# A change to a kernel

A Trainium2 kernel in raw Bass. Each change is traced through the code before it is run; then its result is given, and at the end why.

## The inputs

From the reference program:

~~~python
kernel_name = 'mk_gps_d2_gnn_r16_a4d18e'
~~~

The reference program's inputs, by name, type and shape:

~~~text
x: float32 [3125, 256]
src: int32 [50000]
dst: int32 [50000]
edge_attr_384: float32 [50000, 384]
L0_gnn_Wq: float32 [256, 256]
L0_gnn_bq: float32 [256]
L0_gnn_Wk: float32 [256, 256]
L0_gnn_bk: float32 [256]
L0_gnn_Wv: float32 [256, 256]
L0_gnn_bv: float32 [256]
L0_gnn_Wskip: float32 [256, 256]
L0_gnn_bskip: float32 [256]
L0_gnn_Wgate: float32 [1, 768]
L0_gnn_bgate: float32 [1]
L0_gnn_ln_w: float32 [256]
L0_gnn_ln_b: float32 [256]
L0_gnn_prelu_a: float32 []
L0_mix_Wqkv: float32 [256, 768]
L0_mix_Wproj: float32 [256, 256]
L0_mix_bproj: float32 [256]
L0_mix_ln_g: float32 [256]
L0_mix_ln_b: float32 [256]
L0_mix_Wg1: float32 [256, 64]
L0_mix_bg1: float32 [64]
L0_mix_Wg2: float32 [64, 256]
L0_mix_bg2: float32 [256]
L0_ffn_Wr: float32 [256, 8]
L0_ffn_br: float32 [8]
L0_ffn_W1: float32 [8, 256, 256]
L0_ffn_b1: float32 [8, 256]
L0_ffn_g1: float32 [8, 256]
L0_ffn_be1: float32 [8, 256]
L0_ffn_m1: float32 [8, 256]
L0_ffn_v1: float32 [8, 256]
L0_ffn_W2: float32 [8, 256, 256]
L0_ffn_b2: float32 [8, 256]
L0_ffn_g2: float32 [8, 256]
L0_ffn_be2: float32 [8, 256]
L0_ffn_m2: float32 [8, 256]
L0_ffn_v2: float32 [8, 256]
L0_ffn_Wo: float32 [8, 256, 256]
L0_ffn_bo: float32 [8, 256]
L1_gnn_W_edge: float32 [256, 384]
L1_gnn_b_edge: float32 [256]
L1_gnn_W_node: float32 [256, 256]
L1_gnn_b_node: float32 [256]
L1_gnn_base_weight: float32 [256, 256]
L1_gnn_spline_weight: float32 [256, 256, 7]
L1_gnn_spline_scaler: float32 [256, 256]
L1_mix_w_qkv: float32 [768, 256, 5]
L1_mix_bn_gamma: float32 [768]
L1_mix_bn_beta: float32 [768]
L1_mix_w_dw: float32 [768, 1, 5]
L1_mix_w_pw: float32 [768, 32, 1]
L1_mix_w_res: float32 [256, 512, 1]
L1_mix_b_res: float32 [256]
L1_ffn_W1: float32 [256, 1024]
L1_ffn_b1: float32 [1024]
L1_ffn_Wg: float32 [1024, 8]
L1_ffn_bg: float32 [8]
L1_ffn_Wd: float32 [8, 1024, 256]
L1_ffn_bd: float32 [8, 256]
~~~

## The kernel

This version passes the check below. Parts that the changes do not touch are left out, as marked.

~~~python
from contextlib import ExitStack
import numpy as np
import concourse.bass as bass
from concourse import mybir
from concourse.alu_op_type import AluOpType as ALU
F32 = mybir.dt.float32
I32 = mybir.dt.int32
I16 = mybir.dt.int16
BF16 = mybir.dt.bfloat16
F32R = mybir.dt.float32r
ACT = mybir.ActivationFunctionType
AX = mybir.AxisListType
P = 128
N = 3125
NT = -(-N // P)
NP = NT * P
F = 256
FT = F // P
U = 5
TU = NT // U
# ... lines 21 to 38 left out
RING = 8
FRONTS = 4
FIRST, HIDE, SECOND, THIRD = TU, TU, NT // FRONTS, TU
FOLD = FIRST + HIDE + SECOND
MIXED = FOLD + 1 + THIRD
FEWEST = {UN: 2, RING: MIXED + 2}
assert SECOND * FRONTS + 1 == NT
STEPS = -(-(NT * -(-ET // G) + 2 * RING) // P) * P
assert STEPS % RING == 0 and STEPS <= NP * 2
HEADS = 4
# ... lines 49 to 61 left out
MT = MC // P
# ... lines 63 to 65 left out
        self.eng, self.sem, self.n, self.base = eng, sem, 0, 0
# ... lines 67 to 86 left out
    def sem(self, name):
        return self.ctx.enter_context(self.nc.semaphore(f"{self.name}_{name}"))
# ... lines 89 to 107 left out
def front(nc, a, m, banks):
    R = ET // ROW_TILES
# ... lines 110 to 112 left out
    with Stage(nc, "front") as st:
# ... lines 114 to 116 left out
        early = m.area[0:R, 0:STEPS // 2].bitcast(BF16)
# ... lines 118 to 143 left out
        before = st.sb("before", [R, R])
# ... lines 145 to 149 left out
        pairs, edges, nodes, ends_loaded, loaded = (st.sem(x) for x in ("pairs", "edges", "nodes", "ends_loaded", "loaded"))
        x_in = [st.sem(f"x_in{n}") for n in range(TU)]
        filled, made, numbered, halved, named = (st.sem(x) for x in ("filled", "made", "numbered", "halved", "named"))
        own, counted, added, begun, listed, worded, steps_kept = (
            st.sem(x) for x in ("own", "counted", "added", "begun", "listed", "worded", "steps_kept"))
        var_ready, std_ready, rows_ready, turned, copied = (
            st.sem(x) for x in ("var_ready", "std_ready", "rows_ready", "turned", "copied"))
        opened, seeded, product, biased, made_v, kept_v = (
            st.sem(x) for x in ("opened", "seeded", "product", "biased", "made_v", "kept_v"))
# ... lines 159 to 162 left out
        def bank(i):
# ... lines 164 to 169 left out
        with nc.Block() as whole:
# ... lines 171 to 276 left out
            def _(act):
# ... lines 278 to 280 left out
                def seed(t):
                    nc.scalar.activation(bank_v(t), b[:, 2], ACT.Copy).then_inc(seeded, 1)
                def columns(t):
                    act.wait_ge(turned, t + 1)
                    nc.scalar.activation(m.xT[:, :, t * P:(t + 1) * P], bank_x(t).rearrange("p (f n) -> p f n", f=FT), ACT.Copy).then_inc(copied, 1)
                def keep_v(t):
# ... lines 287 to 289 left out
                    nc.scalar.activation(qv[:, t % U, F:2 * F], bank_v(t), ACT.Copy).then_inc(kept_v, 1)
                root(0)
                act.wait_ge(loaded, 32 * KINDS)
                act.wait_ge(opened, 1)
# ... lines 294 to 306 left out
            def _(dve):
# ... lines 308 to 321 left out
                def bias(t):
# ... lines 323 to 325 left out
                    nc.vector.tensor_tensor(qv[:, t % U, 0:F], bank(2 * t), b[:, 0], ALU.add).then_inc(biased, 1)
                    dve.wait_ge(product, 2 * t + 2)
                    nc.vector.tensor_tensor(keys[:, t], bank(2 * t + 1), b[:, 1], ALU.add).then_inc(biased, 1)
                moments(0)
                dve.wait_ge(pairs, 16)
# ... lines 331 to 355 left out
                def compare(first, to):
                    dve.wait_ge(numbered, 1)
                    nc.vector.tensor_scalar(to, number, first, None, ALU.is_ge).then_inc(begun, 1)
                def rounds():
# ... lines 360 to 406 left out
def last_round(eng, m, many=UN):
    at = 3 if many == RING else 1
    return eng.value_load(m.rounds[0:1, at:at + 1], min_val=FEWEST[many] - 1, max_val=STEPS // many - 1)
# ... lines 410 to 415 stand in the diff
        k = flat[:, 0:SLOTS * F].rearrange("p (t f) -> p t f", f=F)
# ... lines 417 to 420 left out
        spare = m.area[:, 0:UN * G * P + 2 * G * F + G * 2 * F]
# ... lines 422 to 428 left out
        CH = U * P
# ... lines 430 to 451 left out
        mivec_loaded, b1_summed, gained, hidden, scaled, gelu, turned, hT_kept, chunked, seen_gelu, seen_sig = (
# ... lines 453 to 458 stand in the diff
        def numbers(u):
# ... lines 460 to 462 left out
        with nc.Block() as block:
            @block.sync
            def _(sp):
# ... lines 466 to 468 left out
                sp.dma_start(wv, a["mix_wv"]).then_inc(w_loaded, 16)
# ... lines 470 to 476 stand in the diff
                            sp.wait_ge(gathered[u * G + g], r * 16 + 16)
# ... lines 478 to 480 left out
                        else:
# ... lines 482 to 491 stand in the diff
                act.sem_inc(kT_kept, FT)
                act.sem_inc(ekv_kept, 1)
                def sources(r, u):
# ... lines 495 to 497 left out
                    nc.scalar.activation(ix[:, u * G:(u + 1) * G], m.src[:, bass.ds(i, G)], ACT.Copy).then_inc(index, 1)
                def take_tile(t):
                    act.wait_ge(front_made, t + 1)
                    nc.scalar.activation(x_tile[:, 0], kT[:, :, bass.ds(t * P, P)], ACT.Copy).then_inc(tiled, 1)
                    nc.scalar.activation(x_tile[:, 1], m.xT[:, :, bass.ds(t * P, P)], ACT.Copy).then_inc(tiled, 1)
                def keep_front(t, k):
                    act.wait_ge(front_made, t + 2)
                    act.wait_ge(back_made, t + (EKV, 0, 0, 1)[k])
                    nc.scalar.activation(ekv[k % EKV], banks[6][:], ACT.Copy).then_inc(ekv_kept, 1)
# ... lines 507 to 511 left out
                def take_chunk(n):
                    act.wait_ge(hidden, n + 1)
                    nc.scalar.activation(x_chunk, m.xT[:, :, bass.ds(n * CH, CH)], ACT.Copy).then_inc(chunked, 1)
# ... lines 515 to 517 left out
                def keep_hidden(n):
                    act.wait_ge(turned, n + 1)
                    nc.scalar.activation(hT[:, bass.ds(n * CH, 3 * P)], banks[7][0:GH, 0:3 * P], ACT.Copy).then_inc(hT_kept, 1)
                    nc.scalar.activation(hT[:, bass.ds(n * CH + 3 * P, CH - 3 * P)], banks[6][0:GH, 0:CH - 3 * P], ACT.Copy).then_inc(hT_kept, 1)
                def open_gate(n, j):
                    i = n * 4 + j
                    act.wait_ge(gated, i + 1)
                    act.wait_ge(mixed, i + 1)
# ... lines 526 to 528 left out
                nc.scalar.activation(k[0:P // 2, NT:SLOTS], k[0:P // 2, 1:NT], ACT.Copy).then_inc(k_spread, 1)
                act.wait_ge(spread_in, 1)
                nc.scalar.activation(m.twice[:], m.twice[:], ACT.Sqrt).then_inc(spread_root, 1)
                with act.Fori(0, FIRST) as n:
                    for u in range(RING):
                        sources(n + 1, u)
                        if u % 2:
                            j = u // 2
                            act.wait_ge(product, n * 4 + (j + 1))
                            nc.scalar.activation(kT[:, j % 2, bass.ds((n * 2 + j // 2) * CW, CW)], banks[6 + j % 2][:, 0:CW], ACT.Copy).then_inc(kT_kept, 1)
# ... lines 539 to 563 left out
                for f in range(FT):
                    act.wait_ge(folded, f + 1)
                    nc.scalar.activation(wqc[:, f], banks[6][:, f * F:(f + 1) * F], ACT.Copy).then_inc(wq_kept, 1)
                with act.Fori(0, THIRD) as n:
                    for u in range(RING):
                        sources(n + (FOLD + 2), u)
                        if u % 2:
                            open_gate(n, u // 2)
# ... lines 572 to 577 stand in the diff
                    for u in range(RING):
                        pool.wait_ge(index, r * RING + (u + 1))
# ... lines 580 to 587 left out
            def _(pe):
# ... lines 589 to 633 left out
                def turn(n):
# ... lines 635 to 638 left out
                    tr.then_inc(turned, 1)
# ... lines 640 to 646 left out
                def products(n, j):
# ... lines 648 to 653 left out
                    pe.wait_ge(mixed, i + 1)
# ... lines 655 to 668 left out
                def carry(words):
                    for x, word in zip(carried, words[RING:]):
                        pe.reg_mov(x, word)
                last = last_round(pe, m, RING)
# ... lines 673 to 723 left out
                with pe.Fori(0, THIRD) as n:
# ... lines 725 to 729 left out
                    carry(words)
                with pe.Fori(MIXED, last) as r:
# ... lines 732 to 734 left out
                    carry(words)
                words = words_here()
                for u in range(RING):
                    keys(last, u, words[u])
# ... lines 739 to 744 stand in the diff
                dve.sem_inc(k_made, UN)
                dve.sem_inc(reduced, 2)
# ... lines 747 to 750 left out
                dve.sem_inc(mixed, 1)
# ... lines 752 to 762 left out
                def score(r, u, words, more):
# ... lines 764 to 773 left out
                    nc.vector.tensor_reduce(dot[:, u % 2], qk[:, u % 2].rearrange("p (g h d) -> p g h d", g=G, h=HEADS),
                                            AX.X, ALU.add).then_inc(reduced, 1)
# ... lines 776 to 782 left out
                last = last_round(dve, m, RING)
# ... lines 784 to 786 left out
                def carry(words):
# ... lines 788 to 796 left out
                def peak(n, j):
                    c, hf = j % 2, j // 2
                    dve.wait_ge(kT_kept, n * 4 + (j + 3))
                    nc.vector.tensor_reduce(tops[:, c, bass.ds(n * 2 + hf, 1)], kT[:, c, bass.ds(n * CH + hf * CW, SHORT if hf else CW)],
                                            AX.X, ALU.max).then_inc(own, 1)
                def widen(n):
                    dve.wait_ge(hidden, n + 2)
                    h = hid.rearrange("p (u g) -> p u g", u=U)
                    nc.vector.tensor_tensor(h, banks[6][:, 0:U * GH].rearrange("p (u g) -> p u g", u=U),
                                            m.twice[:, bass.ds(n * U, U)].unsqueeze(2).to_broadcast([P, U, GH]), ALU.mult).then_inc(scaled, 1)
                def shift_hidden(n):
                    h = hid.rearrange("p (u g) -> p u g", u=U)
                    dve.wait_ge(scaled, n * 2 + 1)
                    nc.vector.tensor_tensor(h, h, b1.unsqueeze(1).to_broadcast([P, U, GH]), ALU.add).then_inc(scaled, 1)
                def mix(n, j):
# ... lines 812 to 814 left out
                    nc.vector.tensor_tensor(m.mixed[:, bass.ds(n, 1), c, hf * CW:(hf + 1) * CW], banks[7][:, 0:CW].unsqueeze(1), gate.unsqueeze(1),
                                            ALU.mult).then_inc(mixed, 1)
# ... lines 817 to 828 left out
                nc.vector.tensor_reduce(top[:], tops, AX.X, ALU.max, negate=True).then_inc(shift, 1)
# ... lines 830 to 884 left out
def largest_scores(nc, a, m, banks):
    TR = ROW_TILES
    R = ET // TR
    ROW = TR * P
    with Stage(nc, "largest") as st:
        odd = m.sums[:, NT:SLOTS].rearrange("p t f -> p (t f)")
        S, wide, W = (odd[:, j * HEADS * ROW:(j + 1) * HEADS * ROW].rearrange("p (h e) -> p h e", h=HEADS) for j in range(3))
        S, V, W = S[0:R], wide[0:R], W[0:R]
# ... lines 893 to 896 left out
        downs = st.sb("downs", [R, 1])
        tails = st.sb("tails", [R, 2, HEADS])
        low = st.sb("low", [R, 2, 1])
        scan_in = st.sb("scan_in", [HEADS, 2, R])
        carried = st.sb("carried", [HEADS, R + 1])
# ... lines 902 to 907 stand in the diff
                for j, x in enumerate(("dst_scan", "before_scan", "after_scan")):
# ... lines 909 to 911 left out
            def _(pool):
                nc.gpsimd.memset(m.sums[:, 0:NT], 0.0)
# ... lines 914 to 933 stand in the diff
                        tr = nc.tensor.transpose(banks[b][:, h * R:(h + 1) * R], W[:, h, b * P:(b + 1) * P], m.ident[0:R, 0:R])
# ... lines 935 to 940 stand in the diff
                                         banks[b][:, 0:HEADS * R].rearrange("p (h r) -> p r h", h=HEADS), ACT.Copy)
            @block.vector
            def _(dve):
                c = Chain(dve, own)
                dve.wait_ge(loaded, 48)
                for j in range(2):
                    c(nc.vector.tensor_tensor(bound[:, j], dst[:, 0], dst[:, j + 1], ALU.not_equal))
                    c(nc.vector.tensor_scalar(bound[:, j], bound[:, j], -BIG, None, ALU.mult))
                    c(nc.vector.tensor_reduce(low[:, j], bound[:, j], AX.X, ALU.min))
# ... lines 950 to 954 left out
                def scan(out, by, seen, first, back):
                    step = slice(None, None, -1) if back else slice(None)
                    for h in range(HEADS):
                        c(nc.vector.tensor_tensor_scan(out[:, h, step], by[:, step], seen[:, h, step],
                                                       -BIG if first is None else first[:, h:h + 1], ALU.add, ALU.max))
                for j, (seen, out) in enumerate(((S, V), (V, W))):
# ... lines 961 to 963 left out
                    c(nc.vector.tensor_copy(tails[:, 0], W[:, :, edge]))
# ... lines 965 to 971 stand in the diff
                    c(nc.vector.tensor_tensor_scan(out_c, scan_in[:, 1, step], scan_in[:, 0, step], -BIG, ALU.add, ALU.max))
# ... lines 973 to 981 stand in the diff
def unordered_scores(nc, a, m, st, S, wide):
    R, _, ROW = S.shape
    node_of = st.sb("node_of", [P, NT])
    to = st.sb("to", [P, ROW], I32)
# ... lines 986 to 993 left out
        st.sem(x) for x in ("named", "rows_kept", "arrived", "used", "maxed", "stored", "own2", "indexed", "taken", "gathers"))
    gathered = st.gather_sem("gathered")
    rows_begun = st.sem("rows_begun")
    with nc.Block() as block:
        @block.sync
        def _(sp):
            with sp.If(sp.value_load(m.unsorted[0:1, 0:1], min_val=0, max_val=1) > 0):
                sp.dma_start(m.d_rows, S[:].rearrange("r h e -> r (h e)")).then_inc(kept, 16)
                sp.wait_ge(kept, 16)
                with sp.Fori(0, R) as r:
                    sp.wait_ge(used, r + 1)
                    sp.dma_start(row.rearrange("p h e -> p (h e)"),
                                 m.d_rows[bass.ds(r, 1), :].to_broadcast([P, HEADS * ROW])).then_inc(arrived, 16)
                    sp.dma_start(to[:], a["dst_scan"][bass.ds(r, 1), :].to_broadcast([P, ROW])).then_inc(arrived, 16)
# ... lines 1008 to 1025 left out
        def _(dve):
            with dve.If(dve.value_load(m.unsorted[0:1, 0:1], min_val=0, max_val=1) > 0):
# ... lines 1028 to 1033 left out
                with dve.Fori(0, R) as r:
                    dve.wait_ge(arrived, r * 32 + 32)
                    nc.vector.tensor_copy(mask[:, 0], to[:]).then_inc(own, 1)
                    dve.wait_ge(own, r * (4 * NT + 1) + (start + 1))
                    dve.sem_inc(rows_begun, 1)
                    with dve.Fori(0, NT) as t:
# ... lines 1040 to 1043 left out
                        nc.vector.tensor_tensor(wide[:], row, mask[:, 1].unsqueeze(1).to_broadcast([P, HEADS, ROW]), ALU.add).then_inc(own, 1)
                        dve.wait_ge(own, done + 2)
                        nc.vector.tensor_reduce(row_best[:], wide[:], AX.X, ALU.max).then_inc(own, 1)
                        dve.wait_ge(own, done + 3)
                        b = best[:, bass.ds(t, 1), :]
                        nc.vector.tensor_tensor(b, b, row_best[:].unsqueeze(1), ALU.max).then_inc(own, 1)
# ... lines 1050 to 1053 left out
                with dve.Fori(0, ET) as j:
                    dve.wait_ge(gathered, j * 16 + 16)
                    nc.vector.tensor_copy(m.probs[:, bass.ds(j, 1), :], got[:].unsqueeze(1)).then_inc(taken, 1)
# ... lines 1057 to 1063 left out
    for at, to in ((slice(0, half), slice(1, NT)), (slice(half, P), slice(0, NT - 1))):
        whole = m.sums[at, to, 0:wide]
        nc.vector.tensor_tensor(whole, whole, m.sums[at, NT:SLOTS, 0:wide], ALU.add)
def attention_sums(nc, a, m, banks):
    WIDE = F + HEADS
    with Stage(nc, "attend") as st:
# ... lines 1070 to 1076 left out
        diff, exps, free, vec_loaded = st.sem("diff"), st.sem("exps"), st.sem("free"), st.sem("vec_loaded")
        cleared, merged = st.sem("cleared"), st.sem("merged")
        arrived = [st.sem(f"arrived{u}") for u in range(RING)]
        with nc.Block() as block:
            @block.sync
            def _(sp):
                for j, x in enumerate(("gnn_bskip", "gnn_ln_w", "gnn_ln_b", "mix_bproj")):
                    sp.dma_start(m.vec[:, j], a[x]).then_inc(vec_loaded, 16)
                sp.dma_start(m.vec[:, 4:7], a["gnn_wgate"]).then_inc(vec_loaded, 16)
# ... lines 1086 to 1100 stand in the diff
                act.wait_ge(diff, 3)
                nc.scalar.activation(m.probs[:], m.probs[:], ACT.Exp, scale=float(HD) ** -0.5).then_inc(exps, 1)
# ... lines 1103 to 1119 left out
                last = last_round(act, m, RING)
# ... lines 1121 to 1142 left out
            def _(dve):
# ... lines 1144 to 1158 left out
                def keep(r, u, word):
# ... lines 1160 to 1163 left out
                    nc.vector.tensor_tensor(at, at, banks[u][:, 0:WIDE].unsqueeze(1), ALU.add).then_inc(kept, 1)
# ... lines 1165 to 1174 left out
                last = last_round(dve, m, RING)
# ... lines 1176 to 1190 left out
                dve.wait_ge(kept, last * RING + 2 * RING)
# ... lines 1192 to 1213 left out
def node_layers(nc, a, m, banks):
    CH = U * P
# ... lines 1216 to 1219 left out
    with Stage(nc, "nodes") as st:
# ... lines 1221 to 1224 left out
        wr = st.sb("wr", [P, FT, XQ])
        br = st.sb("br", [P, XQ])
        bo = st.sb("bo", [XQ, F])
# ... lines 1228 to 1245 left out
        def columns(at):
            return flat[:, at:at + U * F].rearrange("p (f n) -> p f n", f=FT)
        skip, hrow = chunk(0), chunk(U * F)
        res = chunk(steps_at)
        h1, h2 = columns(steps_at + U * F), columns(steps_at + 2 * U * F)
        bskip, ln_w, ln_b, bproj, gate_skip, gate_res, gate_both, bnode = (m.vec[:, k] for k in range(8))
        loaded, own, std_bn, scales, x_biased, own_pool = (
            st.sem(x) for x in ("loaded", "own", "std_bn", "scales", "x_biased", "own_pool"))
# ... lines 1254 to 1268 stand in the diff
                yield c, c + 1 if c + 1 < TU else None, c if 0 <= c < TU else None, c - 1 if c >= 1 else None
        def tiles(c):
# ... lines 1271 to 1275 left out
        def pairs(c):
            for k in range(3):
                n = min(2, U - 2 * k)
                yield banks[SPARE + k][:, 0:n * F].rearrange("p (t f) -> p t f", f=F), slice(2 * k, 2 * k + n), slice(c * U + 2 * k, c * U + 2 * k + n)
        with nc.Block() as block:
            @block.sync
            def _(sp):
# ... lines 1283 to 1289 stand in the diff
                        sp.dma_start(m.x[:, tiles(e)], a["x"][e * CH:(e + 1) * CH].rearrange("(t p) f -> p t f", p=P)).then_inc(x_back[e], 16)
                    if e == few:
# ... lines 1292 to 1294 left out
                for q in range(TU):
                    sp.wait_ge(h_kept, q + 1)
                    sp.dma_start(m.d_h[q * CH:(q + 1) * CH, :].rearrange("(t p) f -> p t f", p=P), h_row(q)).then_inc(h_stored, 16)
# ... lines 1298 to 1305 stand in the diff
                        sp.wait_ge(steps_known, 16)
                        for u in range(UN):
                            i = edge_tile(sp, sp.value_load(m.first[0:1, u:u + 1]))
                            sp.wait_ge(outs, ((TU - 1) * XQ + few + 2 + u // 2) * U)
                            sp.dma_start(m.conv_eT[:, u], a["edges"][:, bass.ds(i, G)]).then_inc(conv_loaded, 16)
# ... lines 1311 to 1314 left out
                for e in range(XQ):
                    sp.wait_ge(wload[e], 48)
# ... lines 1317 to 1323 stand in the diff
                sp.wait_ge(h_stored, 16 * TU)
            @block.gpsimd
            def _(pool):
                for p in range(TU):
# ... lines 1328 to 1330 left out
                    nc.gpsimd.tensor_tensor(m.x[:, tiles(p)], m.x[:, tiles(p)], bproj.unsqueeze(1).to_broadcast([P, U, F]), ALU.add).then_inc(x_biased, 1)
# ... lines 1332 to 1336 left out
                pool.wait_ge(h_made, TU - 1)
                pool.wait_ge(h_stored, 16 * (TU - 1))
                for made_no in number_windows(nc, m):
                    made_no.then_inc(numbered, 1)
            @block.tensor
            def _(pe):
                freed = []
                def take(sem, n):
                    if freed:
                        pe.wait_ge(*freed.pop())
                    freed.append((sem, n))
# ... lines 1348 to 1375 left out
                def rows_of(src, weight, sem):
                    for u in range(U):
                        for f in range(FT):
                            mm = nc.tensor.matmul(half(u), src(u, f), weight[:, f], start=f == 0, stop=f == FT - 1)
                    mm.then_inc(sem, 1)
                def turn(rows, sem):
                    for u in range(U):
                        for f in range(FT):
                            tr = nc.tensor.transpose(half(u)[:, f * P:(f + 1) * P], rows(u)[:, f * P:(f + 1) * P], m.ident[:])
                    tr.then_inc(sem, 1)
                for c, p, x, q in rounds():
                    if q == TU - 1:
# ... lines 1388 to 1390 left out
                            mm = nc.tensor.matmul(banks[u][:, 0:G * F], m.zeros[:, 0:P], m.zeros[:, 0:G * F], start=True, stop=True)
                        mm.then_inc(opened, 1)
# ... lines 1393 to 1402 stand in the diff
                            pe.wait_ge(rows_c, q + 1)
                            take(kept_c, 3 * q + 3)
# ... lines 1405 to 1413 stand in the diff
                            for u in range(U):
                                mm = nc.tensor.matmul(banks[SPARE + u // 3][0:XQ, u % 3 * P:(u % 3 + 1) * P], w[:, x * U + u], m.ident[:],
                                                      start=True, stop=True)
                            mm.then_inc(turned_w, 1)
                        if e == 5 and p is not None:
                            pe.wait_ge(rows_b, p + 1)
                            take(kept_b, 3 * p + 3)
                            turn(lambda u: skip[:, u], turned_b)
# ... lines 1422 to 1435 left out
                pe.wait_ge(conv_loaded, 16 * (2 + UN))
                for u in range(2):
                    pe.wait_ge(seeded, u + 1)
                    edge_products(nc, m, banks, u).then_inc(begun_sums, 1)
            @block.scalar
            def _(act):
                act.wait_ge(std_bn, 1)
                nc.scalar.activation(sc[:], sc[:], ACT.Sqrt).then_inc(std_bn, 1)
                def columns_of(c, sem):
                    for bank, _, t in pairs(c):
                        nc.scalar.activation(m.xT[:, :, t.start * P:t.stop * P].rearrange("p f (t n) -> p t f n", n=P),
                                             bank.rearrange("p t (f n) -> p t f n", n=P), ACT.Copy).then_inc(sem, 1)
                for c, p, x, q in rounds():
                    for e in range(XQ):
# ... lines 1450 to 1473 left out
                        if e == 5 and x is not None:
                            act.wait_ge(turned_w, 2 * x + 1)
                            for k in range(2):
                                n = min(3, U - 3 * k) * P
                                nc.scalar.activation(wT[:, 3 * k * P:3 * k * P + n], banks[SPARE + k][0:XQ, 0:n], ACT.Copy).then_inc(kept_w, 1)
# ... lines 1479 to 1484 left out
                act.wait_ge(conv_loaded, 16 * (2 + UN))
                act.wait_ge(opened, 1)
                for u in range(UN):
                    edge_bias(nc, m, banks, u).then_inc(seeded, 1)
            @block.vector
            def _(dve):
                c_ = Chain(dve, own)
                def all_of(work_of):
                    for ins in work_of:
                        ins.then_inc(own, 1)
                        c_.n += 1
                    dve.wait_ge(own, c_.n)
# ... lines 1497 to 1508 left out
                def merge(k):
                    at, to, odd = list(window_halves(U, NT))[k]
# ... lines 1511 to 1521 left out
                for c, p, x, q in rounds():
                    for e in range(XQ):
                        if e == 0:
# ... lines 1525 to 1536 left out
                            if p is not None:
# ... lines 1538 to 1540 left out
                                all_of(nc.vector.tensor_tensor(res[:, u].rearrange("p (h d) -> p h d", h=HEADS),
                                                               s[:, u, 0:F].rearrange("p (h d) -> p h d", h=HEADS),
                                                               inv[:, u].unsqueeze(2).to_broadcast([P, HEADS, HD]), ALU.mult) for u in range(U))
                                for u in range(U):
                                    c_(nc.vector.scalar_tensor_tensor(junk[:], res[:, u], 1.0, gate_res, ALU.mult, ALU.mult,
                                                                      accum_out=dots[:, 1, u:u + 1]))
                                if p == 0:
# ... lines 1548 to 1557 stand in the diff
                                nc.vector.tensor_tensor(dots[:, 0], dots[:, 0], dots[:, 1], ALU.add).then_inc(z_ready, 1)
                            if q is not None:
                                gains(2, std_c, q + 1)
                                all_of(normal(2, m.rows[:, tiles(q)], m.x[:, tiles(q)]))
                                dve.sem_inc(rows_c, 1)
                        if e == 2 and p is not None:
                            c_(nc.vector.tensor_tensor(skip, skip, res, ALU.subtract))
                            dve.wait_ge(gate_ready, p + 1)
# ... lines 1566 to 1574 stand in the diff
                            all_of(nc.vector.scalar_tensor_tensor(res[:, u], res[:, u], mv[:, 0, u, 0:1], ln_w, ALU.subtract, ALU.mult) for u in range(U))
                            all_of(nc.vector.scalar_tensor_tensor(res[:, u], res[:, u], rstd[:, 0, u:u + 1], ln_b, ALU.mult, ALU.add) for u in range(U))
                        if e == 4:
                            if p is not None:
                                xc = m.x[:, tiles(p)]
                                c_(nc.vector.tensor_scalar(skip, res, 0.0, m.slope[:], ALU.min, ALU.mult))
                                c_(nc.vector.scalar_tensor_tensor(res, res, 0.0, skip, ALU.max, ALU.add))
# ... lines 1582 to 1584 left out
                            if q is not None:
                                dve.wait_ge(h_made, q + 1)
# ... lines 1587 to 1632 left out
def edge_convolution(nc, a, m, banks):
    with Stage(nc, "conv") as st:
# ... lines 1635 to 1641 left out
        index, made, ready, multiplied, kept, seeded = (
            st.sem(x) for x in ("index", "made", "ready", "multiplied", "kept", "seeded"))
# ... lines 1644 to 1651 left out
        with nc.Block() as block:
            @block.sync
            def _(sp):
                for u in range(UN):
                    sp.sem_inc(arrived[u], 16)
                for to, x in ((m.base_w, "base_w"), (m.spline_w, "spline_w"), (m.scaler, "spline_scaler"), (m.ball_w, "ball_w")):
                    sp.dma_start(to, a[x]).then_inc(later, 16)
# ... lines 1659 to 1666 left out
            def _(act):
                def sources(r, u):
                    t, i = step_at(act, m, r * UN + u)
                    act.wait_ge(messaged, r * UN + (u + 1))
                    nc.scalar.activation(ix[:, u * G:(u + 1) * G], m.src[:, bass.ds(i, G)], ACT.Copy).then_inc(index, 1)
                def seed(u):
                    edge_bias(nc, m, banks, u).then_inc(seeded, 1)
                def round_off(r, u):
                    act.wait_ge(messaged, r * UN + (u + 1 + UN))
                    act.wait_ge(multiplied, r * UN + (u + 1))
                    nc.scalar.activation(coarse[:, u], msg[:, u % 2], ACT.Copy).then_inc(rounded, 1)
                act.sem_inc(seeded, UN)
                for u in range(UN):
                    sources(0, u)
                last = last_round(act, m)
# ... lines 1682 to 1700 left out
            def _(dve):
# ... lines 1702 to 1718 left out
                def keep(r, u):
# ... lines 1720 to 1725 left out
                    for part, tile in ((slice(0, P // 2), high), (slice(P // 2, P), low)):
                        at = m.sums[part, bass.ds(tile, 1), 0:F]
                        nc.vector.tensor_tensor(at, at, acc(u)[part].unsqueeze(1), ALU.add).then_inc(kept, 1)
                last = last_round(dve, m)
# ... lines 1730 to 1744 left out
            def _(pe):
# ... lines 1746 to 1760 left out
                last = last_round(pe, m)
# ... lines 1762 to 1773 left out
def spline_layer(nc, a, m, banks):
# ... lines 1775 to 1777 left out
    with Stage(nc, "spline") as st:
# ... lines 1779 to 1789 left out
        turned, copied, own, own_act, wides, squares, nears, bases, made, added, knots = (
            st.sem(x) for x in ("turned", "copied", "own", "own_act", "wides", "squares", "nears", "bases", "made", "added", "knots"))
        norms, lns, ln, scaled, tmade, tcopied, h_made, h_kept, h_seen = (
# ... lines 1793 to 1969 left out
def ball_attention(nc, a, m, banks):
# ... lines 1971 to 1973 left out
    CH = U * P
    with Stage(nc, "ball") as st:
        gb = st.sb("gb", [P, 2, MT])
        wdw = st.sb("wdw", [P, MT])
        mix = st.sb("mix", [P, MT, 2, P])
# ... lines 1979 to 2171 left out
def top_expert(nc, a, m, banks):
    CH = U * P
# ... lines 2174 to 2182 left out
    with Stage(nc, "top") as st:
# ... lines 2184 to 2210 left out
        before, ones, column, junk = (spare[:, KEPT + 4 * NT * XQ + i * P:KEPT + 4 * NT * XQ + (i + (1 if i < 3 else FT)) * P] for i in range(4))
# ... lines 2212 to 2216 left out
        experts, turned, staged, summed, x_stored = (st.sem(x) for x in ("experts", "turned", "staged", "summed", "x_stored"))
# ... lines 2218 to 2223 left out
        with nc.Block() as block:
# ... lines 2225 to 2257 left out
            def _(pe):
# ... lines 2259 to 2265 left out
                def first(ch):
# ... lines 2267 to 2480 left out
        with nc.Block() as block:
# ... lines 2482 to 2523 left out
            def _(act):
                for j in range(SLOTS):
                    for q in range(2):
# ... lines 2527 to 2529 left out
                        nc.scalar.activation(hS[:, j % U * HID + q * HALF:j % U * HID + (q + 1) * HALF], banks[j % 2 * 2 + q][:, 0:HALF],
                                             ACT.Copy).then_inc(copied, 1)
# ... lines 2532 to 2545 left out
def network(nc, a, out):
    ctx = ExitStack()
    with ctx:
# ... lines 2549 to 2551 left out
        m.psum = ctx.enter_context(nc.psum_tensor("bank", [P, 8 * 512], F32))
        banks = [m.psum[:, i * 512:(i + 1) * 512] for i in range(8)]
        m.out = out
        m.ident = sb("ident", [P, P])
# ... lines 2556 to 2558 left out
        m.xT = sb("xT", [P, FT, NP])
# ... lines 2560 to 2564 left out
        area, m.node, m.src, m.dst, m.rounds, m.first, m.unsorted = (
            step_ctx.enter_context(nc.sbuf_tensor(name, shape, dt)) for name, shape, dt in (
                ("area", [P, NP + STEPS], F32), ("node", [P, SLOTS], F32),
                ("src", [P, ET], I32), ("dst", [P, ET], F32), ("rounds", [1, 4], I32), ("first", [1, UN], I32),
                ("unsorted", [1, 1], I32)))
# ... lines 2570 to 2576 stand in the diff
        m.spline_w = spare[:, 2 * FT * F:(2 + KS) * FT * F].rearrange("p (f k n) -> p f k n", f=FT, k=KS)
        m.ball_w = spare[:, (2 + KS) * FT * F:(2 + KS) * FT * F + FT * MC].rearrange("p (f n) -> p f n", f=FT)
# ... lines 2579 to 2581 left out
        m.vec, m.bgate, m.slope = (vec_ctx.enter_context(nc.sbuf_tensor(name, shape, F32)) for name, shape in (
            ("vec", [P, 8, F]), ("bgate", [P, 1]), ("slope", [P, 1])))
        mix_ctx = ctx.enter_context(ExitStack())
        m.wqT, m.wg1, both, m.bg1, m.bg2, m.mix_ln = (
            mix_ctx.enter_context(nc.sbuf_tensor(name, shape, F32)) for name, shape in (
                ("wqT", [P, FT, F]), ("wg1", [P, FT, GH]), ("mix_both", [P, 2 * F]), ("bg1", [P, GH]), ("bg2", [P, FT]),
                ("mix_ln", [P, 2, FT])))
        m.wg2 = both[0:GH, 0:F]
        m.context = both[:, F:2 * F].rearrange("p (f n) -> p f n", f=FT)
        m.wskip, m.wproj = m.wqT[:], both[:].rearrange("p (f n) -> p f n", f=FT)
# ... lines 2592 to 2605 left out
        m.d_t = nc.dram_tensor("projected", (P, MT, NP), F32, kind="Internal").ap()
# ... lines 2607 to 2704 left out
~~~

## The check

Each version is built for the chip and then run in the instruction-level simulator with its race detector on. The run must end, and the outputs must be finite and agree with the reference within bounds. A version can fail by a data race, a semaphore race, a deadlock, NaN or inf, wrong values, a read of memory that it has not written, or a refusal by the build. The simulator fills memory that was never written with NaN and refuses most reads of bytes that still belong to an earlier tile.

## Change 1, to the kernel above

~~~diff
--- before.py
+++ after.py
@@ -410,6 +410,30 @@
 def rounds_of(eng, m, many=UN):
     at = 2 if many == RING else 0
     return eng.value_load(m.rounds[0:1, at:at + 1], min_val=FEWEST[many], max_val=STEPS // many)
+EARLY_MIX = 2
+EARLY_TILES = ([("skip", t, min(t + 2, NT)) for t in range(0, NT, 2)]
+               + [("mix", c * U + u, c * U + min(u + 2, U)) for c in range(EARLY_MIX) for u in range(0, U, 2)])
+EARLY_IN_SCORES = 4
+EARLY_BESIDE_SCANS = (7, 5, 3)
+assert EARLY_IN_SCORES + sum(EARLY_BESIDE_SCANS) == len(EARLY_TILES)
+def early_columns(m, kind, first, last):
+    if kind == "skip":
+        return m.xT[:, :, first * P:last * P]
+    c, u = divmod(first, U)
+    return m.mixed[:, c, :, u * P:(u + last - first) * P]
+def early_product(nc, m, bank, fill):
+    kind, first, last = fill
+    columns = early_columns(m, *fill)
+    weight = m.wskip if kind == "skip" else m.wproj
+    for u in range(last - first):
+        for f in range(FT):
+            mm = nc.tensor.matmul(bank[:, u * F:(u + 1) * F], columns[:, f, u * P:(u + 1) * P], weight[:, f], start=f == 0, stop=f == FT - 1)
+    return mm
+def early_rows(m, fill):
+    return early_columns(m, *fill).rearrange("p f (t n) -> p t f n", n=P)
+def early_copy(nc, m, bank, fill):
+    kind, first, last = fill
+    return nc.scalar.activation(early_rows(m, fill), bank[:, 0:(last - first) * F].rearrange("p (t f n) -> p t f n", f=FT, n=P), ACT.Copy)
 def edge_scores(nc, a, m, banks):
     with Stage(nc, "scores") as st:
         flat = m.sums[:].rearrange("p t f -> p (t f)")
@@ -453,6 +477,7 @@
             st.sem(x) for x in ("mivec_loaded", "b1_summed", "gained", "hidden", "scaled", "gelu", "turned", "hT_kept", "chunked", "seen_gelu", "seen_sig"))
         context_made, folded, wq_kept, gated, sig, made, mixed = (
             st.sem(x) for x in ("context_made", "folded", "wq_kept", "gated", "sig", "made", "mixed"))
+        early_loaded, early_made, early_kept = st.sem("early_loaded"), st.sem("early_made"), st.sem("early_kept")
         k_spread, gathers, seen = st.sem("k_spread"), st.sem("gathers"), st.sem("seen")
         stored = [st.sem(f"stored{u}") for u in range(RING)]
         gathered = [st.gather_sem(f"gathered{g}") for g in range(RING * G)]
@@ -470,7 +495,7 @@
                 for to, x in ((m.wqT, "mix_wqT"), (m.wg1, "mix_wg1"), (m.wg2, "mix_wg2"), (m.bg1, "mix_bg1"), (m.bg2, "mix_bg2"), (m.mix_ln, "mix_ln")):
                     sp.dma_start(to[:], a[x]).then_inc(mivec_loaded, 16)
                 rounds = rounds_of(sp, m, RING)
-                with sp.Fori(0, rounds) as r:
+                def store_round(r):
                     for u in range(RING):
                         t, i = step_at(sp, m, r * RING + u)
                         for g in range(G):
@@ -482,10 +507,18 @@
                             sp.wait_ge(stored[u - UN], r * 16 + 32)
                         sp.sem_inc(seen, 1)
                         sp.dma_start(m.d_v[u % UN][:, bass.ds(i, G), :], qv(u)[:, :, F:2 * F]).then_inc(stored[u], 16)
+                with sp.Fori(0, MIXED + 1) as r:
+                    store_round(r)
+                sp.wait_ge(mixed, TU * 4 + 1)
+                sp.dma_start(m.wskip, a["gnn_wskip"]).then_inc(early_loaded, 16)
+                sp.dma_start(m.wproj, a["mix_wproj"]).then_inc(early_loaded, 16)
+                with sp.Fori(MIXED + 1, rounds) as r:
+                    store_round(r)
                 for u in range(RING):
                     sp.wait_ge(stored[u], rounds * 16 + 16)
                     sp.sem_inc(seen, 1)
                 sp.wait_ge(mivec_loaded, 16 * 6)
+                sp.wait_ge(early_loaded, 32)
             @block.scalar
             def _(act):
                 act.sem_inc(freed, RING)
@@ -572,6 +605,9 @@
                 with act.Fori(MIXED + 1, rounds_of(act, m, RING)) as r:
                     for u in range(RING):
                         sources(r, u)
+                for fill in range(EARLY_IN_SCORES):
+                    act.wait_ge(early_made, fill + 1)
+                    early_copy(nc, m, banks[6 + fill % 2], EARLY_TILES[fill]).then_inc(early_kept, 1)
             @block.gpsimd
             def _(pool):
                 with pool.Fori(0, rounds_of(pool, m, RING)) as r:
@@ -739,6 +775,13 @@
                     if u + UN - 1 < RING:
                         words.append(word_at(pe, m, last * RING + (u + UN - 1)))
                         spread_out(last, u + UN - 1, words[-1])
+                    if u == 0:
+                        pe.wait_ge(early_loaded, 32)
+                        pe.wait_ge(mixed, TU * 4 + 1)
+                    for fill in range(u * EARLY_IN_SCORES // RING, (u + 1) * EARLY_IN_SCORES // RING):
+                        if fill >= 2:
+                            pe.wait_ge(early_kept, fill - 1)
+                        early_product(nc, m, banks[6 + fill % 2], EARLY_TILES[fill]).then_inc(early_made, 1)
             @block.vector
             def _(dve):
                 dve.sem_inc(hots, UN)
@@ -902,6 +945,10 @@
         carry = st.sb("carry", [R, HEADS])
         loaded, own, rows, scans, turned, done, backs, kept = (
             st.sem(x) for x in ("loaded", "own", "rows", "scans", "turned", "done", "backs", "kept"))
+        early_made, early_kept = st.sem("early_made"), st.sem("early_kept")
+        def fills(part):
+            first = sum(EARLY_BESIDE_SCANS[:part])
+            return range(first, first + EARLY_BESIDE_SCANS[part])
         with nc.Block() as block:
             @block.sync
             def _(sp):
@@ -914,20 +961,27 @@
                 number_windows(nc, m)
             @block.tensor
             def _(pe):
+                def early(part):
+                    for k in fills(part):
+                        if k >= 3:
+                            pe.wait_ge(early_kept, k - 2)
+                        early_product(nc, m, banks[5 + k % 3], EARLY_TILES[EARLY_IN_SCORES + k]).then_inc(early_made, 1)
                 for h in range(HEADS):
                     for b in range(TR):
                         tr = nc.tensor.transpose(banks[h][0:R, b * P:(b + 1) * P],
                                                  m.scores[:, h].rearrange("p (r b) -> p b r", b=TR)[:, b], m.ident[:])
                     tr.then_inc(rows, 1)
+                early(0)
                 for j in range(2):
                     pe.wait_ge(scans, 2 * j + 1)
                     for i in range(2):
-                        nc.tensor.transpose(banks[4 + i][0:HEADS, 0:R], tails[:, i], m.ident[0:R, 0:R]).then_inc(turned, 1)
+                        nc.tensor.transpose(banks[4][0:HEADS, i * P:i * P + R], tails[:, i], m.ident[0:R, 0:R]).then_inc(turned, 1)
                     if j == 0:
-                        nc.tensor.transpose(banks[7][0:1, 0:R], downs[:], m.ident[0:R, 0:R])
+                        nc.tensor.transpose(banks[4][0:1, 2 * P:2 * P + R], downs[:], m.ident[0:R, 0:R])
                     pe.wait_ge(scans, 2 * j + 2)
                     part = carried[:, 1:R + 1] if j else carried[:, 0:R]
-                    nc.tensor.transpose(banks[6][0:R, 0:HEADS], part, m.ident[0:HEADS, 0:HEADS]).then_inc(turned, 1)
+                    nc.tensor.transpose(banks[4][0:R, 3 * P:3 * P + HEADS], part, m.ident[0:HEADS, 0:HEADS]).then_inc(turned, 1)
+                    early(j + 1)
                 pe.wait_ge(done, 1)
                 for b in range(TR):
                     for h in range(HEADS):
@@ -935,6 +989,12 @@
                     tr.then_inc(backs, 1)
             @block.scalar
             def _(act):
+                def early(part):
+                    for k in fills(part):
+                        act.wait_ge(early_made, k + 1)
+                        early_copy(nc, m, banks[5 + k % 3], EARLY_TILES[EARLY_IN_SCORES + k]).then_inc(early_kept, 1)
+                for part in range(3):
+                    early(part)
                 for b in range(TR):
                     act.wait_ge(backs, b + 1)
                     nc.scalar.activation(m.probs[:].rearrange("p (r b) h -> p b r h", b=TR)[:, b],
@@ -965,7 +1025,7 @@
                     nc.vector.tensor_copy(tails[:, 1], low[:, j].to_broadcast([R, HEADS])).then_inc(scans, 1)
                     dve.wait_ge(turned, 3 * j + 2)
                     c(nc.vector.tensor_copy(scan_in[:, 0], banks[4][0:HEADS, 0:R]))
-                    c(nc.vector.tensor_copy(scan_in[:, 1], banks[5][0:HEADS, 0:R]))
+                    c(nc.vector.tensor_copy(scan_in[:, 1], banks[4][0:HEADS, P:P + R]))
                     c(nc.vector.memset(carried[:], -BIG))
                     step = slice(R - 1, None, -1) if back else slice(None)
                     out_c = carried[:, R - 1::-1] if back else carried[:, 1:R + 1]
@@ -973,9 +1033,9 @@
                     dve.sem_inc(scans, 1)
                     dve.wait_ge(turned, 3 * j + 3)
                     if j == 0:
-                        c(nc.vector.tensor_reduce(downs[0:1], banks[7][0:1, 0:R], AX.X, ALU.max))
+                        c(nc.vector.tensor_reduce(downs[0:1], banks[4][0:1, 2 * P:2 * P + R], AX.X, ALU.max))
                         c(nc.vector.tensor_copy(m.unsorted[:], downs[0:1]))
-                    c(nc.vector.tensor_copy(carry[:], banks[6][0:R, 0:HEADS]))
+                    c(nc.vector.tensor_copy(carry[:], banks[4][0:R, 3 * P:3 * P + HEADS]))
                     scan(out, bound[:, j], seen, carry, back)
                 dve.sem_inc(done, 1)
         unordered_scores(nc, a, m, st, S, wide)
@@ -1086,15 +1146,13 @@
                 sp.dma_start(m.vec[:, 7], a["gnn1_bnode"]).then_inc(vec_loaded, 16)
                 sp.dma_start(m.bgate[:], a["gnn_bgate"]).then_inc(vec_loaded, 16)
                 sp.dma_start(m.slope[:], a["gnn_slope"]).then_inc(vec_loaded, 16)
-                sp.dma_start(m.wskip, a["gnn_wskip"]).then_inc(vec_loaded, 16)
-                sp.dma_start(m.wproj, a["mix_wproj"]).then_inc(vec_loaded, 16)
                 with sp.Fori(0, rounds_of(sp, m, RING)) as r:
                     for u in range(RING):
                         t, i = step_at(sp, m, r * RING + u)
                         sp.wait_ge(weighted, r * RING + (u + 1))
                         sp.sem_inc(free, 1)
                         sp.dma_start(v[:, u], m.d_v[u % UN][:, bass.ds(i, G), :]).then_inc(arrived[u], 16)
-                sp.wait_ge(vec_loaded, 16 * 10)
+                sp.wait_ge(vec_loaded, 16 * 8)
             @block.scalar
             def _(act):
                 act.sem_inc(multiplied, RING)
@@ -1254,15 +1312,15 @@
         wload = [st.sem(f"wload{e}") for e in range(XQ)]
         x_back = [st.sem(f"x_back{p}") for p in range(TU)]
         hid, relu, outs, summed, begun = (st.sem(x) for x in ("hid", "relu", "outs", "summed", "begun"))
-        skipped, skip_kept, projected, proj_kept = (st.sem(x) for x in ("skipped", "skip_kept", "projected", "proj_kept"))
+        projected, proj_kept = (st.sem(x) for x in ("projected", "proj_kept"))
         z_ready, gate_ready, var_a, std_a, var_b, std_b, rows_b, turned_b, kept_b = (
             st.sem(x) for x in ("z_ready", "gate_ready", "var_a", "std_a", "var_b", "std_b", "rows_b", "turned_b", "kept_b"))
         logits, zs, exps, w_ready, turned_w, kept_w, biased = (
             st.sem(x) for x in ("logits", "zs", "exps", "w_ready", "turned_w", "kept_w", "biased"))
         var_c, std_c, rows_c, turned_c, kept_c, h_made, h_kept, h_stored = (
             st.sem(x) for x in ("var_c", "std_c", "rows_c", "turned_c", "kept_c", "h_made", "h_kept", "h_stored"))
-        (steps_known, conv_loaded, wnode_back, opened, seeded, begun_sums, numbered) = (
-            st.sem(x) for x in ("steps_known", "conv_loaded", "wnode_back", "opened", "seeded", "begun_sums", "numbered"))
+        (steps_known, conv_loaded, opened, seeded, begun_sums, numbered) = (
+            st.sem(x) for x in ("steps_known", "conv_loaded", "opened", "seeded", "begun_sums", "numbered"))
         steps_back, bn_loaded, merged = st.sem("steps_back"), st.sem("bn_loaded"), st.sem("merged")
         def rounds():
             for c in range(-1, TU + 1):
@@ -1283,7 +1341,7 @@
                 for to, x in ((raw[:, 0], "ffn_bn1"), (raw[:, 1], "ffn_bn2")):
                     sp.dma_start(to, a[x]).then_inc(bn_loaded, 16)
                 sp.dma_start(m.x[:, tiles(0)], a["x"][0:CH].rearrange("(t p) f -> p t f", p=P)).then_inc(x_back[0], 16)
-                for to, x in ((wr[:], "ffn_wr"), (br[:], "ffn_br"), (bo[:], "ffn_bo"), (m.wnode, "gnn1_wnode")):
+                for to, x in ((wr[:], "ffn_wr"), (br[:], "ffn_br"), (bo[:], "ffn_bo"), (m.wskip, "gnn1_wnode")):
                     sp.dma_start(to, a[x]).then_inc(loaded, 16)
                 for e in range(XQ):
                     if 0 < e < TU:
@@ -1298,8 +1356,6 @@
                     if q == 0:
                         sp.dma_start(m.first[:], m.d_steps[0:1, 0:UN]).then_inc(steps_known, 16)
                     if q == TU - 2:
-                        sp.wait_ge(skipped, TU)
-                        sp.dma_start(m.wskip, a["gnn1_wnode"]).then_inc(wnode_back, 16)
                         sp.wait_ge(outs, ((TU - 1) * XQ + few + 1) * U)
                         sp.dma_start(m.conv_w, a["gnn1_wedge"]).then_inc(conv_loaded, 16)
                         sp.dma_start(m.conv_b, a["gnn1_bedge"]).then_inc(conv_loaded, 16)
@@ -1317,7 +1373,6 @@
                 for p in range(TU):
                     sp.wait_ge(x_back[p], 16)
                 sp.wait_ge(steps_back, 16)
-                sp.wait_ge(wnode_back, 16)
                 sp.wait_ge(conv_loaded, 16 * (2 + UN))
                 sp.wait_ge(begun_sums, 2)
                 sp.wait_ge(numbered, 3)
@@ -1393,10 +1448,7 @@
                     for e in range(XQ):
                         if x is not None:
                             expert(x, e)
-                        if e == 0 and p is not None:
-                            take(skip_kept, p + 1)
-                            rows_of(lambda u, f: m.xT[:, f, p * CH + u * P:p * CH + (u + 1) * P], m.wskip, skipped)
-                        if e == 1 and p is not None:
+                        if e == 1 and p is not None and p >= EARLY_MIX:
                             take(proj_kept, p + 1)
                             rows_of(lambda u, f: m.mixed[:, p, f, u * P:(u + 1) * P], m.wproj, projected)
                         if e == 2 and q is not None:
@@ -1405,9 +1457,7 @@
                             turn(lambda u: m.rows[:, q * U + u], turned_c)
                         if e == 3 and q is not None:
                             take(h_kept, q + 1)
-                            if q == TU - 1:
-                                pe.wait_ge(wnode_back, 16)
-                            rows_of(lambda u, f: m.xT[:, f, q * CH + u * P:q * CH + (u + 1) * P], m.wnode if q + 1 < TU else m.wskip, h_made)
+                            rows_of(lambda u, f: m.xT[:, f, q * CH + u * P:q * CH + (u + 1) * P], m.wskip, h_made)
                         if e == 4 and x is not None:
                             pe.wait_ge(w_ready, x + 1)
                             take(kept_w, 2 * x + 2)
@@ -1548,10 +1598,10 @@
                                     norms_of_experts()
                         if e == 1:
                             if p is not None:
-                                dve.wait_ge(skipped, p + 1)
-                                all_of(nc.vector.tensor_tensor(skip[:, at], bank, bskip.unsqueeze(1).to_broadcast([P, at.stop - at.start, F]), ALU.add)
-                                       for bank, at, _ in pairs(p))
-                                dve.sem_inc(skip_kept, 1)
+                                all_of(nc.vector.tensor_tensor(skip[:, at].rearrange("p t (f n) -> p t f n", f=FT),
+                                                               early_rows(m, ("skip", t.start, t.stop)),
+                                                               bskip.rearrange("p (f n) -> p f n", f=FT).unsqueeze(1).to_broadcast([P, at.stop - at.start, FT, P]),
+                                                               ALU.add) for _, at, t in pairs(p))
                                 for u in range(U):
                                     c_(nc.vector.scalar_tensor_tensor(junk[:], skip[:, u], 1.0, gate_skip, ALU.mult, ALU.mult,
                                                                       accum_out=dots[:, 0, u:u + 1]))
@@ -1566,9 +1616,13 @@
                             all_of(nc.vector.scalar_tensor_tensor(res[:, u], skip[:, u], g[:, u:u + 1], res[:, u], ALU.mult, ALU.add) for u in range(U))
                             moments(0, res)
                             dve.sem_inc(var_a, 1)
-                            dve.wait_ge(projected, p + 1)
                             dve.wait_ge(x_biased, p + 1)
-                            all_of(nc.vector.tensor_tensor(m.x[:, t], m.x[:, t], bank, ALU.add) for bank, _, t in pairs(p))
+                            if p < EARLY_MIX:
+                                all_of(nc.vector.tensor_tensor(m.x[:, t].rearrange("p t (f n) -> p t f n", f=FT), m.x[:, t].rearrange("p t (f n) -> p t f n", f=FT),
+                                                               early_rows(m, ("mix", t.start, t.stop)), ALU.add) for _, _, t in pairs(p))
+                            else:
+                                dve.wait_ge(projected, p + 1 - EARLY_MIX)
+                                all_of(nc.vector.tensor_tensor(m.x[:, t], m.x[:, t], bank, ALU.add) for bank, _, t in pairs(p))
                             dve.sem_inc(proj_kept, 1)
                         if e == 3 and p is not None:
                             gains(0, std_a, p + 1)
@@ -2570,7 +2624,6 @@
         m.area = area[:]
         m.ids = m.area[:, 0:NP].bitcast(I16)[:, 0:SLOTS * P].rearrange("p (t n) -> p t n", n=P)
         m.steps = m.area[0:1, NP:NP + STEPS].bitcast(I32)
-        m.wnode = m.area[:, 2 * U * F:2 * U * F + FT * F].rearrange("p (f n) -> p f n", f=FT)
         m.mixed = m.rows[:].rearrange("p t f -> p (t f)").rearrange("p (c f n) -> p c f n", c=TU, f=FT)
         spare = m.xT[:].rearrange("p f n -> p (f n)")
         m.base_w, m.scaler = (spare[:, k * FT * F:(k + 1) * FT * F].rearrange("p (f n) -> p f n", f=FT) for k in range(2))
~~~

### Trace

1. Hunks in order.
 - New helpers: `EARLY_TILES`, `early_product` (PE, xT or mixed columns times wskip or wproj, into one bank), `early_copy` (ACT, bank back into those columns).
 - Scores stage: three semaphores. Sync's loop is split at `MIXED + 1`, with wskip and wproj loaded between. ACT does 4 copies at the end; PE does 4 products in the last round, in banks 6 and 7.
 - Largest stage: 15 products in banks 5, 6 and 7. The small transposes formerly in banks 4 to 7 all move into bank 4, at columns 0, P, 2P and 3P. The DVE reads move with them.
 - Attend: two loads go; the wait becomes 16*8.
 - Nodes: `skipped`, `skip_kept`, `wnode_back` go. `gnn1_wnode` loads into `m.wskip` at the start. Skip rows come from xT, and the projections of chunks 0 and 1 from `m.mixed`.
 - Network: `m.wnode` goes.

2. Counts. NT = 25, TU = 5, U = 5. The skip entries are t = 0, 2, ..., 24, so 13. Mix entries are 2 chunks times u = 0, 2, 4, so 6. The total is 19 and 4 + 7 + 5 + 3 = 19, so the assert holds. The last skip entry is tile 24 alone, and each chunk's last mix entry is one tile. Two tiles take 2*256 = 512 fp32, exactly one bank. The second tile's start clears bits, not the first tile's finished data.

3. Layout. The product puts nodes on partitions and 256 features along the bank. `early_copy` stores feature f*128+n at `[f, t*P+n]`. The DVE reads the same view through `early_rows(m, ("skip", t.start, t.stop))`, with odd or even starts both expressible. For chunk 1, `t.start` is 5, 7, 9, and mix divmod gives c = 1, u = 0, 2, 4, which match. The view has three free dims, t, f and n, and bskip is broadcast over t; both inputs are SBUF with all partitions.

4. Can Sync's split loop hang? FOLD = 5+5+6 = 16 and MIXED = 22. Sync stores rounds 0 to 22, then waits for `mixed` >= 21. DVE gives 1 at the start and 4 per n in five trips, so 21, during the THIRD rounds, whose ACT sources run at most to round 4+18 = 22. Nothing printed in that section needs a store of round 23. `FEWEST` for RING is 24, so the second loop has at least one trip.

5. Are wqT and wg2 free when loaded? The last mix product feeds the final `mixed` increment, so the gate matmuls with wg2 have finished and wqT was used at the fold. PE waits `early_loaded` 32 before its first product. Full counts of two DMAs are awaited together, which is sound.

6. Scores PE against ACT. The fills fall at u = 1, 3, 5, 7. Fill 2 waits `early_kept` 1 and fill 3 waits 2. ACT reaches the copies after `sources(last, 7)`. Those index copies depend on ring slots of the preceding round, as far as printed; the wait inside `sources` is left out. Banks 6 and 7 belong to the front work, closed by `pe.wait_ge(mixed, TU * 4 + 1)`. xT is rewritten by ACT only after `early_made`, hence after the columns are read.

7. Largest stage, early banks. k = 0, 1, 2 use banks 5, 6, 7; k = 3 waits kept 1 and reuses bank 5; k = 14 waits kept 12 and reuses bank 7 after k = 11. ACT runs 0 to 14 with `early_made` k+1. These waits order both directions. The row transposes use banks 0 to 3 and the early ones never touch them.

8. Bank 4, j = 0. PE waits `scans` 1, then issues tails 0 into columns 0:R (`turned` = 1) and tails 1 into P:P+R (`turned` = 2). It next issues `nc.tensor.transpose(banks[4][0:1, 2 * P:2 * P + R], downs[:], ...)`, with no wait before it and no increment. DVE does `dve.wait_ge(turned, 3 * j + 2)`, which is 2, then `tensor_copy(scan_in[:, 0], banks[4][0:HEADS, 0:R])`. Is anything between the downs transpose and that read? `turned` 2 is attached to the transpose before it, and PE's next wait, `scans` 2, stands after it. So the downs write and the two DVE reads are unordered. Before, downs went to bank 7 while DVE read banks 4 and 5.

9. Do disjoint columns save it? The downs output is on partition 0, and the reads cover partitions 0 to 3: same bank, same quadrant. The Trainium skill's PSUM page says a TensorE write with a VectorE access to one bank and quadrant collides even at disjoint columns, and must be guarded by bank. The bytes do not overlap, so by bytes alone there is no conflict. The conflict is of the bank.

10. Other bank 4 meetings. The carried transpose waits `scans` 2, after the chained reads. DVE reads downs and carry only after `turned` 3, by when in-order PE completion has landed downs. At j = 1 there is no downs; tails wait `scans` 3, after the carry copy is chained. `turned` 5 and 6 are then plain. Only the j = 0 pair is open.

11. Attend: four vectors, wgate, bnode, bgate and slope make 8, so 128 is reached.

12. Nodes. `loaded` still gets four DMAs, and wskip's old contents were last used in the largest stage, closed by the stage boundaries. DVE still increments `proj_kept` for every p, while PE takes it only for p >= 2; `projected` then counts 1, 2, 3, against the wait `p + 1 - EARLY_MIX`. The skip read of xT chunk p precedes the rows that lead to `turned_b`, so ACT's rewrite of the chunk follows. m.mixed chunk p is read before normal() writes rows of q = p at a later round. Sync's removed waits leave no increment needed elsewhere.

13. Weighing: data flow, counts and layout hold. The one fault is the downs transpose writing bank 4 with nothing ordering it against DVE's reads after `turned` 2. It does not depend on data, occurs in every run, and precedes all later stages. Doubt remains over whether the check judges by bank order or by byte or actual overlap, since the transpose is short. The forecast is a reported PSUM bank conflict in the largest stage.

Verdict before the run: it fails with a data race (chance of passing: 36 in 100).

### Result

The version failed with a data race.

~~~text
PsumBankConflict: PSUM bank conflict (core 0): DVE READ(bank) and the earlier PE WRITE(bank) both use PSUM bank 4, partitions 0-31, and nothing orders them: the earlier instruction is PE instruction #1279 and engine DVE is only synchronized with PE instructions through #1278.
Prior Instruction I-7756 :  PE Matmult out=[dt.float32@bank_set+2304:[[4096, 1], [1, 99]]] in=[dt.float32@ident_set:[[128, 99], [1, 99]], dt.float32@largest_downs_set:[[1, 99], [1, 1]]] start_tensor_calc=True stop_tensor_calc=True is_transpose=True tile_size=(128, 32) tile_position=(0, 0) 
Current Instruction I-7898 : DVE TensorCopy wait:S[largest_turned]>=2 out=[dt.float32@largest_scan_in_set:[[198, 4], [1, 99]]] in=[dt.float32@bank_set+2048:[[4096, 4], [1, 99]]]  update:S[largest_own]++1
~~~

## Trying a fix

Step 8 names this fault. PE #1279 is the `downs` transpose at `bank_set+2304`, which is bank 4, column 2P; #1278 is the second tails transpose, where `turned` reaches 2. The repair must place #1279 before the increment DVE awaits, so it moves ahead of the tails.

~~~diff
--- before.py
+++ after.py
@@ -975,8 +975,8 @@
                 for j in range(2):
                     pe.wait_ge(scans, 2 * j + 1)
+                    if j == 0:
+                        nc.tensor.transpose(banks[4][0:1, 2 * P:2 * P + R], downs[:], m.ident[0:R, 0:R])
                     for i in range(2):
                         nc.tensor.transpose(banks[4][0:HEADS, i * P:i * P + R], tails[:, i], m.ident[0:R, 0:R]).then_inc(turned, 1)
-                    if j == 0:
-                        nc.tensor.transpose(banks[4][0:1, 2 * P:2 * P + R], downs[:], m.ident[0:R, 0:R])
                     pe.wait_ge(scans, 2 * j + 2)
                     part = carried[:, 1:R + 1] if j else carried[:, 0:R]
~~~

`turned` at 2 now follows all three transposes in PE order, so both DVE reads of bank 4 are ordered after them. `downs` is still read only after `scans` 1, and no count changes. Later starts in the bank clear bits, not the data at column 2P. The carried transpose still waits for `scans` 2. The risk left is a second fault in the attend or node stages, where many waits were removed and left-out lines matter. Chance of passing: 77 in 100.

The patched version passed the check.

The run confirms that the moved `downs` transpose closes the conflict and that the attend and node changes pass behind it; nothing was run on a chip. It cures the fault: PE's queue order and the existing `turned` count supply the order, with no added wait. It gives up only that the first DVE reads may start before `downs` is transposed; all of the change stays. The try says that the repair must place #1279 before that increment, which is too strict: by the printed code, the `downs` transpose issued after `pe.wait_ge(scans, 2 * j + 2)` and before the carried transpose would come after both reads and still be covered by `turned` 3. That order was not run. No other printed place needs mending.

## Why change 1 failed

The rule that decides the case comes from the message, and the Trainium skill's PSUM page states the same: two engines' accesses to one bank and 32-partition quadrant need an order even where their bytes are disjoint. Before the change `downs` had bank 7, while DVE read banks 4 and 5 at that point.

On a chip the page reports an error with status 1004, and wrong data for colliding reads. Whether these short accesses actually overlap in time was not run.

The trace in hindsight. The forecast was right. Step 8 decided it, and step 9 supplied the bank and quadrant rule. The result settles step 13's doubt: the checker judges a missing order by bank and partitions, not by bytes. Steps 5 and 6 rested partly on left-out lines: the PE gate matmuls and the wait inside `sources`. The patched version keeps both arrangements and passed, in the simulator only.

To carry over. When transposes with separate PSUM banks are packed into one bank, check that every PE write to that bank and quadrant is issued at or before the one whose increment the reader awaits, or else is held until the read is done; an uncounted write after it is unordered against the read and can collide even at disjoint columns.
